# A change to a kernel

A Trainium2 kernel in raw Bass. Each change is traced through the code before it is run; then its result is given, and at the end why.

## The inputs

From the reference program:

~~~python
kernel_name = 'mk_recurrent_d2_jaxref_r8_34a7ce'
~~~

The reference program's inputs, by name, type and shape:

~~~text
L0_attn_x: float32 [4, 1024, 128]
L0_attn_k1: float32 [16, 128]
L0_attn_k2: float32 [16, 128]
L0_attn_k3: float32 [16, 128]
L0_attn_a1: float32 [16, 64, 1]
L0_attn_a2: float32 [16, 64, 1]
L0_attn_b1: float32 [16, 64, 1]
L0_attn_b2: float32 [16, 64, 1]
L0_attn_c: float32 [16, 64, 1]
L0_attn_value_weight: float32 [16, 128, 64]
L0_attn_output_weight: float32 [16, 128, 64]
L0_ffn_norm_w: float32 [128]
L0_ffn_w_macro: float32 [4, 128]
L0_ffn_w_micro: float32 [4, 2, 128]
L0_ffn_w1: float32 [8, 256, 128]
L0_ffn_w2: float32 [8, 128, 256]
L1_attn_rby: float32 [3]
L1_attn_Wq: float32 [128, 128]
L1_attn_bq: float32 [128]
L1_attn_Wk: float32 [128, 128]
L1_attn_bk: float32 [128]
L1_attn_Wv: float32 [128, 128]
L1_attn_bv: float32 [128]
L1_attn_Wo: float32 [128, 128]
L1_attn_bo: float32 [128]
L1_attn_ln_gamma: float32 [128]
L1_attn_ln_beta: float32 [128]
L1_ffn_wqkv: float32 [2, 128, 1536]
L1_ffn_q_scale: float32 [2, 64]
L1_ffn_k_scale: float32 [2, 64]
L1_ffn_wo: float32 [2, 512, 128]
L1_ffn_ln_g: float32 [2, 128]
L1_ffn_ln_b: float32 [2, 128]
L1_ffn_w1: float32 [2, 128, 682]
L1_ffn_b1: float32 [2, 682]
L1_ffn_w2: float32 [2, 341, 128]
L1_ffn_b2: float32 [2, 128]
~~~

## The kernel

This version passes the check below. Parts that the changes do not touch are left out, as marked.

~~~python
from contextlib import ExitStack
import numpy as np
import concourse.bass as bass
from concourse import mybir
from concourse.alu_op_type import AluOpType as ALU
ACT = mybir.ActivationFunctionType
F32 = mybir.dt.float32
BF16 = mybir.dt.bfloat16
I32 = mybir.dt.int32
AX = mybir.AxisListType.X
B, N, W = 4, 1024, 128
P = 128
T = N // P
HALF = 512
# ... lines 15 to 22 left out
H1, DK = 16, 8
GH, NGRP = 4, 4
# ... lines 25 to 30 left out
HALVES = 2 * NGRP
UNITS = HALVES * T
MPH = 32
AHEAD = MPH + 6
CATCH_UP = 8
HL, DL, WIN = 8, 64, 64
INNER = HL * DL
HID = W * 4 * 2 // 3
DEPTH = 2
# ... lines 40 to 49 left out
def build(nc, d, out):
    with ExitStack() as ctx:
# ... lines 52 to 55 left out
        PS = ctx.enter_context(nc.psum_tensor("PS", [P, 8, HALF], F32))
        def pair(i):
            return PS[:, i:i + 2, :].rearrange("p a n -> p (a n)")
        res = {}
        for name, shape, dt in RESIDENT:
            res[name] = sb(name, [P] + list(shape), dt)
        ident, upper, ones = res["ident"], res["upper"], res["ones"]
# ... lines 63 to 72 left out
        cq, ofac, epsr = sc[:, 0:1], sc[:, 1:2], sc[:, 2:3]
        bqc = sc[:, 4:5]
        gam = sb("gam", [P, W])
        x_in = sb("x_in", [P, T, W])
        xf = sb("xf", [P, T, W])
# ... lines 78 to 81 left out
        tmp = sb("tmp", [P, T, W])
        tmp2 = sb("tmp2", [P, T, W])
        xa, s1 = s_at, zz
        xn = xn2
        xT = sb("xT", [P, N])
        st6 = sb("st6", [P, T, 6])
# ... lines 88 to 136 left out
        hs = take([8, HALF])
# ... lines 138 to 153 left out
        xr0, xr0T = xf, x1[:].rearrange("p t w -> p (t w)")
        used[0] = 0
        QS = take([NGRP, 2, N], BF16)
        KS = take([NGRP, 2, N], BF16)
# ... lines 158 to 160 left out
        at = pb_at
        qkf = take([2, N], F32, at); at += 2 * N
        qkr = take([2, N], F32, at); at += 2 * N
        qk3 = take([2, 3, N], BF16, at)
# ... lines 165 to 170 stand in the diff
        used[0] = 0
        kT = take([4, WIN + N])
        qT = take([4, N])
# ... lines 174 to 181 left out
        after = used[0]
        pl = take([3, 2, 4, KEYS])
        pt = take([2, 2, 4, P])
        olT = x_in[:].rearrange("p (q c) n -> p q c n", c=4)
        part = [take([2 * INNER], F32, after + i * 2 * INNER) for i in range(4)]
        hT = take([N], F32, after + 4 * 2 * INNER)
        flat = [v[:].rearrange("p t w -> p (t w)") for v in (tmp, x_in, s_at, tmp2)]
# ... lines 189 to 191 left out
        used[0] = 4 * (WIN + N)
        gl = take([2, HALF])
        hg = take([3, N])
# ... lines 195 to 201 stand in the diff
        l0_names = names[1:names.index("xn2")]
        S = {n: sem(n) for n in names}
        go, x_loaded, out_done, xn_tiles = sem("go"), sem("x_loaded"), sem("out_done"), sem("xn_tiles")
# ... lines 205 to 207 left out
            def link(ins):
                n[0] += 1
                ins.then_inc(s, 1)
                eng.wait_ge(s, n[0])
# ... lines 212 to 225 left out
        for h in range(HALVES):
            for n in range(MPH):
                ring.append(("mx", h, n))
                if n == 1 and 2 <= h:
                    ring.append(("mT", h - 1, 0))
            if h == 0 or h == HALVES - 1:
# ... lines 232 to 244 left out
        def bc(v, shape, axis):
            return v.unsqueeze(axis).broadcast_to(shape)
# ... lines 247 to 251 left out
        def _(sp):
# ... lines 253 to 262 left out
            sp.dma_start(x_in[:], d["x"][0].rearrange("(t p) w -> p t w", p=P)).then_inc(x_loaded, 16)
            sp.sem_inc(S["out_gone"], 1)
            with sp.Fori(0, B) as b:
                x_next = d["x"][bass.ds(b + 1, 1)].rearrange("a (t p) w -> p (a t) w", p=P)
                ob_ = out[bass.ds(b, 1)].rearrange("a (t p) w -> p (a t) w", p=P)
                for i in (0, 2):
                    for qk in range(2):
                        sp.wait_ge(S["bf%d" % (i + 1)], qk + 1)
                        for slot in (K_STACK if qk else Q_STACK)[i]:
                            sp.dma_start((scr_k if qk else scr_q)[:, DK * slot:DK * slot + DK], qk3[:, qk, i, :])\
# ... lines 273 to 279 left out
                def load_max(h):
                    g, hq = h // 2, h % 2
                    sp.wait_ge(S["msp"], h + 1)
                    if h >= 2:
                        sp.wait_ge(S["m_row"], 32 * h)
                    sp.dma_start(scr_m[h % 2].rearrange("i (r c) -> r i c", c=P), msp[0:MPH // 2, h % 2])\
                        .then_inc(S["m_scr"], 16)
                    sp.wait_ge(S["m_scr"], 16 * (h + 1))
                    rows = scr_m[h % 2].rearrange("i (s r n) -> r i s n", r=2, n=HALF)
                    for r in range(2):
                        sp.dma_start(QS[64 * r + STACK:64 * r + STACK + PIECES_M, g, :, HALF * hq:HALF * hq + HALF],
                                     rows[r]).then_inc(S["m_row"], 16)
                def move_out(g):
                    sp.wait_ge(S["on"], 2 * g + 2)
                    for j in range(GH):
                        h = GH * g + j
                        sp.dma_start(o_t[DK * h:DK * h + DK], on[32 * j:32 * j + DK]).then_inc(S["on_moved"], 16)
                        sp.dma_start(den_t[DK * h:DK * h + DK], on[32 * j + DK:32 * j + 2 * DK])\
                            .then_inc(S["on_moved"], 16)
# ... lines 299 to 310 stand in the diff
                    for t in range(T):
                        sp.wait_ge(S["vl"], l * T + t + 1)
                        if l == 0 and t == 0:
# ... lines 314 to 317 left out
                    for t in range(T - 2):
                        shifted = S["hsh%d" % (t % 2)]
                        n = l * (T // 2 - 1) + t // 2
                        sp.wait_ge(S["xf"], 2 * T * l + t + 1)
                        if n:
                            sp.wait_ge(shifted, 32 * n)
                        sp.dma_start(tmp[1:P, t, 64:W], xf[0:P - 1, t, 64:W]).then_inc(shifted, 16)
                        if t == 0:
                            sp.dma_start(tmp[0:1, t, 64:W], d["zero"]).then_inc(shifted, 16)
                        else:
                            sp.dma_start(tmp[0:1, t, 64:W], xf[P - 1:P, t - 1, 64:W]).then_inc(shifted, 16)
                sp.wait_ge(S["xf"], (2 * DEPTH - 1) * T)
                sp.dma_start(x_in[:], x_next).then_inc(x_loaded, 16)
                sp.wait_ge(S["obuf"], 2)
                sp.dma_start(ob_, tmp2[:]).then_inc(out_done, 16)
# ... lines 333 to 341 left out
        def _(pool):
            with pool.Fori(0, B) as b:
# ... lines 344 to 355 left out
                pool.memset(vaug[:, :, :, DK:32], 1.0).then_inc(S["cleared"], 1)
                for k in range(2 * LOOPS):
                    half = slice(T // 2 * (k % 2), T // 2 * (k % 2) + T // 2)
                    for e in range(E - 1):
                        m = E * k + e
                        pool.wait_ge(S["ym"], m + 1)
                        if m:
                            pool.wait_ge(S["z"], m)
# ... lines 364 to 370 stand in the diff
                pool.memset(vz[64:P, 0], 0.0).then_inc(S["cleared"], 1)
                pool.wait_ge(S["cleared"], 3)
                for l in range(DEPTH):
                    for t in range(T + 2):
# ... lines 375 to 379 left out
                        if t >= 2:
                            k = u - 2
                            pool.wait_ge(S["rot"], k + 1)
                            pool.wait_ge(S["rqe"], k + 1)
# ... lines 384 to 399 stand in the diff
            act.wait_ge(S0["dve0"], 1)
            for i in range(2):
# ... lines 402 to 415 left out
            with act.Fori(0, B) as b:
                link = stepper(act, S["act_step"])
                for i in range(2):
                    act.wait_ge(S["xnT_ps"], 4 * i + 4)
                    act.copy(xT[:, i * HALF:i * HALF + HALF], PS[:, 6 + i, :]).then_inc(S["xnT"], 1)
                act.wait_ge(S["clipped"], 1)
                act.activation(ex, cl, ACT.Exp).then_inc(S["ex"], 1)
                def move_v(c):
# ... lines 424 to 427 left out
                    act.copy(vsb[:, c % 2], pair(0)).then_inc(S["vsb"], 1)
                for i in range(2):
                    act.wait_ge(S["xrT_ps"], 4 * i + 4)
                    act.activation(xr0T[:, i * HALF:i * HALF + HALF], PS[:, 6 + i, :], ACT.Identity,
# ... lines 432 to 436 left out
                act.copy(AB3T, pair(4)).then_inc(S["ab3T"], 1)
                act.wait_ge(S["bx_ps"], 1)
                act.copy(bsb[:, 0], pair(6)).then_inc(S["bsb"], 1)
                move_v(1)
                move_v(2)
                for c in range(1, CH):
# ... lines 443 to 445 left out
                    act.copy(bsb[:, c % 2], pair(4)).then_inc(S["bsb"], 1)
# ... lines 447 to 450 left out
                for k in range(2 * LOOPS):
                    for e in range(E):
# ... lines 453 to 468 left out
                        if k in (1, 2) and e == 5:
                            half = slice(T // 2 * ((k + 1) % 2), T // 2 * ((k + 1) % 2) + T // 2)
                            act.wait_ge(S["rt_in"], k + 1)
                            act.activation(re[:, half], re[:, half], ACT.Exp).then_inc(S["rt_ex"], 1)
                        if k == 3 and e == 3:
                            act.wait_ge(S["z"], 3 * E)
                            act.activation(tmp[:, 0:T // 2], zz[:, 0:T // 2], ACT.Silu).then_inc(S["g0"], 1)
                act.wait_ge(S["z"], 4 * E)
                act.activation(tmp[:, T // 2:T], zz[:, T // 2:T], ACT.Silu).then_inc(S["g0"], 1)
                for i in range(2):
                    act.wait_ge(S["xaT_ps"], 4 * i + 4)
                    act.copy(xT[:, i * HALF:i * HALF + HALF], PS[:, i, :]).then_inc(S["xaT"], 1)
                for qk in range(2):
                    act.wait_ge(S["q_ps" if qk == 0 else "k_ps"], 1)
                    if qk == 0:
                        act.activation(qkf[:, 0], pair(2), ACT.Identity, bias=bqc, scale=cq).then_inc(S["qkf"], 1)
                    else:
                        act.activation(qkf[:, 1], pair(4), ACT.Identity, bias=res["bk"][:, 0:1]).then_inc(S["qkf"], 1)
# ... lines 487 to 500 left out
                for n in range(2 * UNITS + 3):
                    if n < 2 * UNITS:
                        act.wait_ge(S["st_ps"], n + 1)
                        if n >= 8:
                            act.wait_ge(S["pv"], n // 2 - 3)
                        act.activation(pb[:, n % 8], pair(2 * (n % 2)), ACT.Exp).then_inc(S["p"], 1)
                    if n >= 16 and n % 16 == 2:
                        h = n // 16 - 1
                        g, hq = h // 2, h % 2
                        act.wait_ge(S["pv"], T * (h + 1))
                        if g and hq == 0:
                            act.wait_ge(S["on_moved"], 128 * g)
                        act.copy(on[:, HALF * hq:HALF * hq + HALF], PS[:, 4, :]).then_inc(S["on"], 1)
                for l in range(DEPTH):
                    for i in range(2):
                        act.wait_ge(S["hT_ps"], 16 * l + 4 * i + 4)
                        act.copy(hT[0:64, i * HALF:i * HALF + HALF], PS[0:64, hT_bank(l, i), :]).then_inc(S["hT"], 1)
                    if l == 0:
                        act.wait_ge(S["cleared"], 3)
                    for t in range(T + 4):
# ... lines 521 to 529 left out
                        if t < T:
# ... lines 531 to 533 left out
                            act.activation(qk_sq[u % 2], pair(2 * (t % 2)), ACT.Square).then_inc(S["sq"], 1)
# ... lines 535 to 564 left out
                    def normed(i):
                        act.wait_ge(S["hT_ps"], 16 * l + 8 + 4 * i + 4)
                        act.activation(xT[:, i * HALF:i * HALF + HALF], PS[:, 1 + i, :], ACT.Identity,
                                       bias=res["ln_b"][:, l:l + 1], scale=res["ln_g"][:, l:l + 1])\
                            .then_inc(S["hT"], 1)
# ... lines 570 to 581 left out
                for i in range(2):
                    act.wait_ge(S["xf"], 2 * T * DEPTH - (T // 2 if i == 0 else 0))
                    act.activation(tmp[:, 4 * i:4 * i + 4], xf[:, 4 * i:4 * i + 4], ACT.Silu).then_inc(S["gfin"], 1)
                meet(act, b)
        @block.vector
        def _(dve):
# ... lines 588 to 594 left out
            def link(ins):
                k0[0] += 1
                ins.then_inc(S0["dve0"], 1)
                dve.wait_ge(S0["dve0"], k0[0])
# ... lines 599 to 660 left out
            def moments(eps, ts):
                a = slice(ts[0], ts[-1] + 1)
                for t in ts:
                    ins = dve.bn_aggr(mv[:, t], st6[:, t])
                link(ins)
                link(dve.tensor_scalar(var[:, a], mv[:, a, 1], eps, None, ALU.add))
                y, t_ = nr_y[:, a], nr_t[:, a]
                link(dve.tensor_scalar(t_.bitcast(I32), var[:, a].bitcast(I32), 1, None, ALU.logical_shift_right))
                link(dve.tensor_scalar(y.bitcast(I32), t_.bitcast(I32), -1.0, RSQRT_SEED, ALU.mult, ALU.add))
            def newton(ts):
                a = slice(ts[0], ts[-1] + 1)
                v, y, t_ = var[:, a], nr_y[:, a], nr_t[:, a]
                link(dve.scalar_tensor_tensor(t_, y, -0.5, y, ALU.mult, ALU.mult))
                link(dve.tensor_tensor(t_, t_, v, ALU.mult))
                link(dve.scalar_tensor_tensor(y, t_, 1.5, y, ALU.add, ALU.mult))
            def offsets(ts):
                a = slice(ts[0], ts[-1] + 1)
                link(dve.scalar_tensor_tensor(nmr[:, a], mv[:, a, 0], -1.0, nr_y[:, a], ALU.mult, ALU.mult))
            def norm_scales(src, eps, ts=range(T)):
                for t in ts:
                    ins = dve.bn_stats(st6[:, t], src[:, t])
                link(ins)
                moments(eps, ts)
                for _ in range(3):
                    newton(ts)
                offsets(ts)
            def norm_apply(src, dst, done, ts=range(T)):
# ... lines 688 to 696 stand in the diff
            with dve.Fori(0, B) as b:
                link = stepper(dve, S["dve_step"])
                def rms_scales(src, dst, ts):
                    a = slice(ts[0], ts[-1] + 1)
                    for t in ts:
                        ins = dve.tensor_tensor_reduce(dst[:, t], src[:, t], src[:, t], 1.0, 0.0, ALU.mult, ALU.add,
# ... lines 703 to 706 left out
                def rms_apply(src, dst, ts):
                    for t in ts:
                        dve.tensor_scalar(dst[:, t], src[:, t], nr_y[:, t:t + 1], None, ALU.mult).then_inc(S["xr"], 1)
# ... lines 710 to 712 left out
                def route_in(r, a):
# ... lines 714 to 719 left out
                    link(dve.tensor_tensor(emac, mac, bc(rsm[:, a, 0], [P, nt, NG], 2), ALU.subtract))
                    dve.tensor_tensor(emic, mic, bc(rsm[:, a, 1:5], [P, nt, NG, EPG], 3), ALU.subtract)\
# ... lines 722 to 736 left out
                    link(dve.tensor_tensor(c2, c2, bc(res["before"][:], sq4, 1), ALU.mult))
# ... lines 738 to 787 left out
                for c in range(CH):
                    dve.wait_ge(S["x_ps"], c + 1)
                    dve.wait_ge(S["vsb"], c + 1)
                    dve.tensor_tensor(pair(2), vsb[:, c % 2], pair(2), ALU.mult).then_inc(S["cv"], 1)
# ... lines 792 to 800 left out
                    dve.tensor_tensor(oT[:, c % 2], sm[:, c % 2], pair(4), ALU.mult).then_inc(S["t1"], 1)
# ... lines 802 to 807 left out
                def last_z(k):
                    half = slice(T // 2 * (k % 2), T // 2 * (k % 2) + T // 2)
# ... lines 810 to 812 left out
                    dve.tensor_tensor(zz[:, half], zz[:, half], ym[:, m % 4], ALU.add).then_inc(S["z"], 1)
                def gate(hf):
                    half = slice(T // 2 * hf, T // 2 * hf + T // 2)
# ... lines 816 to 818 left out
                    ts = range(T // 2 * hf, T // 2 * hf + T // 2)
                    norm_scales(x1, 1e-5, ts)
                    norm_apply(x1, xn2, S["xn2"], ts)
                for k in range(2 * LOOPS):
                    for e in range(E):
                        m = E * k + e
                        half = slice(T // 2 * (k % 2), T // 2 * (k % 2) + T // 2)
# ... lines 826 to 833 left out
                        if k in (1, 2):
                            nh = (k + 1) % 2
                            ts = range(T // 2 * nh, T // 2 * nh + T // 2)
# ... lines 837 to 852 left out
                dve.tensor_tensor(xa[:], xn2[:], pe_tok[:], ALU.add).then_inc(S["xa"], 1)
# ... lines 854 to 856 left out
                for i in range(2):
                    dve.wait_ge(S["v1_ps"], 1)
                    dve.wait_ge(S["cleared"], 1)
                    dve.tensor_tensor(vaug[:, 4 * i:4 * i + 4, :, 0:DK],
                                      PS[:, 6 + i, :].rearrange("p (t h c) -> p t h c", t=4, c=DK),
                                      bc(res["bv"].rearrange("p (h c) -> p h c", c=DK), [P, 4, H1, DK], 1), ALU.add)\
# ... lines 863 to 866 left out
                def max_rows(h):
                    rows = slice(0, MPH // 2)
# ... lines 869 to 872 left out
                    link(dve.tensor_copy(msp[rows, h % 2, 0], m_ps))
                    dve.tensor_tensor(msp[rows, h % 2, 1], m_ps, msp[rows, h % 2, 0], ALU.subtract)\
                        .then_inc(S["msp"], 1)
                for h in range(HALVES):
                    for n in range(MPH):
                        t, hf, j = n // 8, n // 2 % 2, n // 4 % 2 * 2 + n % 2
                        dve.wait_ge(S["mx_ps"], h * MPH + n + 1)
                        dve.tensor_reduce(mxp[:, h % 2, j, t, hf:hf + 1], PS[:, ring_bank("mx", h, n), :], AX, ALU.max)\
                            .then_inc(S["mx"], 1)
                        if n == 2 and h >= 2:
                            max_rows(h - 1)
                    dve.wait_ge(S["mx"], (h + 1) * MPH)
                    link(dve.tensor_reduce(mneg[:, h % 2], mxp[:, h % 2].rearrange("p j t f -> p (j t) f"),
                                           AX, ALU.max))
                    dve.tensor_scalar(mneg[:, h % 2], mneg[:, h % 2], -1.0, None, ALU.mult).then_inc(S["mneg"], 1)
# ... lines 888 to 893 stand in the diff
                        dve.memset(hT[64:P, 0:1], 0.0).then_inc(S["hT_late"], 1)
                    dve.wait_ge(S["hT_ps"], 16 * l + 4 * i + 4)
                    n = HALF - i
                    dve.tensor_copy(hT[64:P, HALF * i + 1:HALF * i + 1 + n], PS[64:P, hT_bank(l, i), 0:n])\
# ... lines 898 to 912 stand in the diff
                        u = l * T + t
                        dve.wait_ge(S["qkv_ps"], u + 1)
# ... lines 915 to 918 left out
                        qk_ps = pair(2 * (t % 2))
                        shape = [P, 2, HL, DL]
                        dve.tensor_tensor(qk_a[u % 4].rearrange("p (q h c) -> p q h c", q=2, c=DL),
                                          qk_ps.rearrange("p (q h c) -> p q h c", q=2, c=DL),
                                          bc(rot_c[:, l, t], shape, 2), ALU.mult)
                        for hf in range(2):
# ... lines 925 to 927 left out
                            ins = dve.tensor_tensor(o, v, bc(w, [P, 2, HL, DL // 2], 2), ALU.mult)
                        ins.then_inc(S["rotb"], 1)
                    for t in range(T + 1):
# ... lines 931 to 936 stand in the diff
                            dve.tensor_reduce(ssq[:, k], qk_sq[(u - 1) % 2].rearrange("p (h c) -> p h c", c=DL),
                                              AX, ALU.add).then_inc(S["ssq"], 1)
                        if 2 <= t and t % 2 == 0:
# ... lines 940 to 944 left out
                            link(dve.reciprocal(y, w))
# ... lines 946 to 948 left out
                    def own_half(t):
                        dve.wait_ge(S["xf"], 2 * T * l + t + 1)
                        dve.tensor_copy(tmp[:, t, 0:64], xf[:, t, 0:64]).then_inc(S["hcp_v"], 1)
                    def late_stats(t):
# ... lines 953 to 957 left out
                        return dve.bn_stats(st6[:, t], tmp[:, t])
                    for u in range(T + 6):
                        n = T * l + u
                        if 2 <= u <= T + 1:
                            m = n - 2
                            dve.wait_ge(S["p_exp"], 8 * (m + 1))
                            link(dve.reciprocal(rl[:, m % 3], sl[:, m % 3]))
                            v = pl[:, m % 3]
                            dve.tensor_tensor(v, v, bc(rl[:, m % 3], [P, 2, 4, KEYS], 3), ALU.mult).then_inc(S["pn"], 1)
# ... lines 967 to 975 left out
                        if u >= 6:
                            t = u - 6
                            dve.wait_ge(S["ol_ps"], l * T + t + 1)
                            dve.tensor_tensor(xf[:, t], xs[:, t], PS[:, 7, 0:W], ALU.add).then_inc(S["xf"], 1)
# ... lines 980 to 991 left out
                                norm_apply(tmp, s_at, S["ffn_tile"], LO)
                                late_stats(4)
                        if 3 <= u <= T + 2:
# ... lines 995 to 1000 left out
                            if u == T + 2:
                                newton(LO)
# ... lines 1003 to 1005 left out
                    dve.tensor_copy(tmp[:, T - 2:T, 64:W], PS[:, 0, 0:W].rearrange("p (t c) -> p t c", t=2))\
# ... lines 1007 to 1009 left out
                    moments(1e-5, HI)
                    for _ in range(3):
                        newton(HI)
                    offsets(HI)
                    def gated(v):
# ... lines 1015 to 1019 left out
                        dve.scalar_tensor_tensor(hg[0:m, i, HALF * hf:HALF * hf + HALF], PS[0:m, 5 + n % 2, :],
                                                 res["b1a"][0:m, l * 3 + i:l * 3 + i + 1], gl[0:m, n % 2], ALU.add, ALU.mult)\
                            .then_inc(S["hg"], 1)
                    def last_add(i):
                        dve.wait_ge(S["y2_ps"], 2 * l + i + 1)
                        v = tmp2[:, 4 * i:4 * i + 4].rearrange("p t w -> p (t w)")
# ... lines 1026 to 1060 stand in the diff
                    dve.wait_ge(S["gfin"], i + 1)
                    link(dve.tensor_tensor(tmp[:, 4 * i:4 * i + 4], tmp[:, 4 * i:4 * i + 4], s1[:, 4 * i:4 * i + 4], ALU.mult))
                    dve.tensor_tensor(tmp2[:, 4 * i:4 * i + 4], tmp[:, 4 * i:4 * i + 4], x1[:, 4 * i:4 * i + 4], ALU.add)\
# ... lines 1064 to 1066 left out
        def _(pe):
            def mm(o, w, v, start=True, stop=True, **kw):
                return pe.matmul(o, w, v, start=start, stop=stop, **kw)
            pe.wait_ge(S0["w_loaded"], 16 * len(RESIDENT))
            for i in range(2):
                for c in range(CH):
                    n = i * CH + c
                    pe.wait_ge(S0["sn"], n + 1)
                    for t in range(T):
                        ins = mm(PS[:, i, H0 * t:H0 * t + H0], sinb[:, n % 2, P * t:P * t + P], res["c_blk"][:, c],
# ... lines 1077 to 1079 left out
            def transposes(src, bank, ready, done, base=0, ts=range(T)):
                for t in ts:
                    if ready:
                        pe.wait_ge(S[ready], base + t + 1)
                    pe.transpose(PS[:, bank + (t - ts[0]) // 4, P * (t % 4):P * (t % 4) + P], src[:, t], ident[:])\
                        .then_inc(S[done], 1)
            with pe.Fori(0, B) as b:
# ... lines 1087 to 1089 left out
                for t in range(T):
                    ins = mm(PS[:, 4, 48 * t:48 * t + 48], xT[:, P * t:P * t + P], res["k123"][:])
# ... lines 1092 to 1099 left out
                def spread(bank, at, v, c, done):
# ... lines 1101 to 1103 left out
                    ins.then_inc(S[done], 1)
# ... lines 1105 to 1112 left out
                mm(PS[:, 5, 0:T * H0], ones[:], rsum, start=False).then_inc(S["den_ps"], 1)
# ... lines 1114 to 1158 left out
                def up(k, c):
                    hf = k % 2
                    up_free(up_at["up", k, c])
                    src = xr0T if k < 2 else xT
                    mm(PS[:, up_bank("up", k, c), :], res["w1e"][:, P * c:P * c + P],
                       src[:, HALF * hf:HALF * hf + HALF]).then_inc(S["up_ps"], 1)
# ... lines 1165 to 1185 left out
                for k in range(2 * LOOPS):
                    if k >= 2:
                        pe.wait_ge(S["xrT"], k + 1)
                    for e in range(E):
                        if k in (1, 2) and e == 3:
                            up_free(up_at["xT", k + 1, 0])
                            hf = (k + 1) % 2
                            for t in range(T // 2):
                                pe.wait_ge(S["xr"], 4 + 4 * k + t + 1)
                                pe.transpose(PS[:, up_bank("xT", k + 1, 0), P * t:P * t + P],
                                             tmp2[:, T // 2 * hf + t], ident[:]).then_inc(S["xrT_ps"], 1)
# ... lines 1197 to 1208 left out
                pe.wait_ge(S["xa"], 1)
# ... lines 1210 to 1217 left out
                for t in range(T):
                    ins = mm(PS[:, 6 + t // 4, W * (t % 4):W * (t % 4) + W], xT[:, P * t:P * t + P], res["wv"][:])
# ... lines 1220 to 1222 left out
                def ring_free(i):
                    if ring_last[i]:
                        kind, h, n = ring_last[i]
                        if kind == "mx":
                            pe.wait_ge(S["mx"], MPH * h + n + 1)
                        else:
                            pe.wait_ge(S["msp"], h + 1)
                def maxima(lo, hi):
                    for m in range(lo, min(hi, MPH * HALVES), 2):
                        h, n = m // MPH, m % MPH
# ... lines 1233 to 1236 left out
                        for r in range(2):
                            ring_free(ring_at["mx", h, n + r])
                        q0 = HALF * hq + P * t
                        for r in range(2):
                            rows = slice(64 * r, 64 * r + STACK)
                            mm(PS[:, ring_bank("mx", h, n + r), :], QS[rows, g, s, q0:q0 + P],
                               KS[rows, g, s, HALF * hf:HALF * hf + HALF], tile_position=(64 * r, 0))\
                                .then_inc(S["mx_ps"], 1)
                        for k in (h - 1, h):
                            if ring_at.get(("mT", k, 0)) == ring_at["mx", h, n + 1] + 1:
                                ring_free(ring_at["mT", k, 0])
                                pe.wait_ge(S["mneg"], k + 1)
                                pe.transpose(PS[0:MPH // 2, ring_bank("mT", k, 0), 0:P], mneg[:, k % 2], ident[:])\
# ... lines 1250 to 1255 stand in the diff
                        u, st = n // 2, n % 2
                        h, kt = u // T, u % T
                        g, hq = h // 2, h % 2
# ... lines 1259 to 1262 left out
                            pe.wait_ge(S["p"], n - 1)
                        for r in range(2):
                            rows = slice(64 * r, 64 * r + STACK + PIECES_M)
# ... lines 1266 to 1271 stand in the diff
                        if i == 0:
                            pe.wait_ge(S["p"], 2 * u + 2)
                        if k == 0 and i == 0 and h:
                            pe.wait_ge(S["on"], h)
                        for j in range(GH):
                            c = HALF * (j % 2) + HALF // 2 * i
                            ins = mm(PS[32 * j:32 * j + 32, 4, HALF // 2 * i:HALF // 2 * i + HALF // 2],
                                     vaug[:, k, GH * (h // 2) + j], pb[:, (2 * u + j // 2) % 8, c:c + HALF // 2],
                                     start=(k == 0 and i == 0), stop=(k == T - 1), tile_position=(0, 32 * j),
                                     skip_group_check=True)
                        if i == 1:
# ... lines 1283 to 1289 stand in the diff
                for l in range(DEPTH):
                    xs = xn2 if l == 0 else xf
# ... lines 1292 to 1297 stand in the diff
                        u = l * T + t
                        if t >= 2:
                            pe.wait_ge(S["vl"], u - 1)
                        w = res["wqkv"][:, l]
                        for i, bank in enumerate((2 * (t % 2), 2 * (t % 2) + 1, 4 + t % 2)):
                            ins = mm(PS[:, bank, :], hT[:, P * t:P * t + P], w[:, HALF * i:HALF * i + HALF])
                        ins.then_inc(S["qkv_ps"], 1)
                    def kq(t):
                        u = l * T + t
                        for i in range(2):
# ... lines 1308 to 1310 left out
                            for c in range(4):
                                ins = pe.transpose(PS[:, 6 + i, P * c:P * c + P],
                                                   qk_a[u % 4][:, HALF * i + P * c:HALF * i + P * c + P], ident[:])
                            ins.then_inc(S["kq_ps"], 1)
                    def scores(t):
# ... lines 1316 to 1318 left out
                        for r in range(2):
                            for b2 in range(2):
                                first = 0 if t == 0 and b2 == 0 else 1
                                mm(PS[64 * b2:64 * b2 + 64, 2 * (n % 2) + r, :].rearrange("p (c k) -> p c k", k=KEYS),
                                   identb[64 * r:64 * r + 64, 64 * r:64 * r + 64],
                                   bc(band[64 * r:64 * r + 64, first], [64, 4, KEYS], 1), stop=False,
                                   tile_position=(64 * r, 64 * b2))
                        for c in range(4):
                            for b2 in range(2):
                                for r in range(2):
                                    rows = slice(64 * r, 64 * r + 64)
                                    w = P * t + WIN * b2
                                    ins = mm(PS[64 * b2:64 * b2 + 64, 2 * (n % 2) + r, KEYS * c:KEYS * c + KEYS],
                                             qT[rows, c, w:w + WIN], kT[rows, c, w:w + KEYS], start=False,
                                             stop=(c == 3), tile_position=(64 * r, 64 * b2))
                        ins.then_inc(S["s_lps"], 1)
                    for t in range(T + 3):
                        if t == 0:
                            pe.wait_ge(S["hT"], 4 * l + (1 if l else 2))
                            pe.wait_ge(S["hT_late"], 3 * l + (2 if l else 3))
                        if t == 3:
                            pe.wait_ge(S["hT"], 4 * l + 2)
                            pe.wait_ge(S["hT_late"], 3 * l + 3)
                        if t < T:
                            qkv(t)
# ... lines 1344 to 1353 stand in the diff
                    scores(0)
                    for u in range(T + 4):
                        n = T * l + u
                        if u + 1 < T:
                            scores(u + 1)
                        if 3 <= u <= T + 2:
# ... lines 1360 to 1367 left out
                            for c in range(4):
                                for b2 in range(2):
                                    for r in range(2):
                                        h = 2 * c + r
                                        ins = mm(PS[64 * r:64 * r + 64, 6, P * c + 64 * b2:P * c + 64 * b2 + 64],
                                                 (vl if b2 else vz)[:, t, DL * h:DL * h + DL],
                                                 pt[:, m % 2, r, c, 64 * b2:64 * b2 + 64], tile_position=(0, 64 * r))
                            ins.then_inc(S["o_lps"], 1)
                        if 2 <= u <= T + 1:
                            m = n - 2
                            pe.wait_ge(S["pn"], m + 1)
                            for r in range(2):
                                if m:
                                    pe.wait_ge(S["ptd" if r else "pt"], m)
                                for c in range(4):
                                    ins = pe.transpose(PS[:, 4 + r, P * c:P * c + P], pl[:, m % 3, r, c], ident[:])
                                ins.then_inc(S["pt_ps"], 1)
                        if 4 <= u <= T + 3:
# ... lines 1386 to 1388 left out
                            pe.wait_ge(S["xf"], 2 * T * l + t)
# ... lines 1390 to 1396 left out
                    pe.wait_ge(S["xf"], (2 * l + 1) * T - 1)
                    last_shift(T - 2, 0)
                    transposes(s_at, 1, "ffn_tile", "hT_ps", T * l, LO)
                    pe.wait_ge(S["xf"], (2 * l + 1) * T)
                    last_shift(T - 1, 64).then_inc(S["sh_ps"], 1)
                    def first(v):
# ... lines 1403 to 1405 left out
                        for part, bank, done, read in ((HID, 3, "g_ps", "gl"), (0, 5, "a_ps", "hg")):
                            if n >= 2:
                                pe.wait_ge(S[read], n - 1)
                            mm(PS[0:m, bank + n % 2, :], res["wf1"][:, l, part + c:part + c + m],
                               xT[:, HALF * hf:HALF * hf + HALF]).then_inc(S[done], 1)
# ... lines 1411 to 1420 left out
                    pe.wait_ge(S["hT"], 4 * l + 3)
# ... lines 1422 to 1424 left out
                    transposes(s_at, 2, "ffn_tile", "hT_ps", T * l, HI)
                    first(2)
                    second(1)
                    pe.wait_ge(S["hT"], 4 * l + 4)
# ... lines 1429 to 1434 left out
                    if l < DEPTH - 1:
                        pe.wait_ge(S["xf"], (2 * l + 1) * T + T // 2)
# ... lines 1437 to 1452 left out
def constants():
# ... lines 1454 to 1476 left out
    half = np.arange(0, DL, 2).astype(f)
# ... lines 1478 to 1548 left out
~~~

## The check

Each version is built for the chip and then run in the instruction-level simulator with its race detector on. The run must end, and the outputs must be finite and agree with the reference within bounds. A version can fail by a data race, a semaphore race, a deadlock, NaN or inf, wrong values, a read of memory that it has not written, or a refusal by the build. The simulator fills memory that was never written with NaN and refuses most reads of bytes that still belong to an earlier tile.

## Change 1, to the kernel above

~~~diff
--- before.py
+++ after.py
@@ -165,6 +165,9 @@
         on = tmp[:].rearrange("p t w -> p (t w)")
         den_t = tmp2[:].rearrange("p t w -> p (t w)")
         o_t = xT[:]
+        MOVED = DK * GH * (NGRP - 1)
+        tok_o = x_in[:, :, 0:32].rearrange("p t (j d) -> p t j d", d=DK)
+        tok_r = x_in[:, :, 32:32 + GH]
         mxp = take([2, GH, T // 2, 2])
         mneg = take([2, MPH // 2])
         msp = take([2, PIECES_M, P], BF16)
@@ -195,7 +198,7 @@
         names = """out_gone xnT_ps xnT lg clipped ex c3 c3T_ps c3T rs den_ps ab ab3 ab3T_ps ab3T v_ps vsb x_ps cv sm bx_ps bsb ax_ps t1 ub o s_ps s
         xr xrT_ps xrT rt rt_read rt_in rt_ex up_ps hs y ym z g0 xn2
         xa xaT_ps xaT q_ps k_ps v1_ps qkf bf1 r1 bf2 bf3 vaug scr_w qs_loaded0 qs_loaded1 qs_loaded2 qs_loaded3 mx_ps mx mneg mT_ps msp m_scr m_row
-        st_ps p pv on on_moved otn xab op_ps x2 s1
+        st_ps p pv on on_moved ot_ps tn ob_ps otn xab op_ps op_rd x2 s1
         sh_ps hsh0 hsh1 hcp_v hT_ps hT hT_late qkv_ps sq rotb rqe qkr kq_ps kq vl s_lps ml p_exp pn ssq ssq_ok rq0 rot vz ptd pt_ps pt o_lps olT ol_ps xf
         ffn_tile g_ps a_ps gl hg y2_ps xb gfin obuf
         cleared dve_step act_step arrive""".split()
@@ -299,12 +302,13 @@
                 load_group(0)
                 load_group(1)
                 for h in range(HALVES):
+                    if h == HALVES - 1:
+                        move_out(NGRP - 2)
                     load_max(h)
                     if h in (0, 2):
                         load_group(2 + h // 2)
-                    if h >= 3 and h % 2 == 1:
+                    if h >= 3 and h % 2 == 1 and h < HALVES - 1:
                         move_out((h - 3) // 2)
-                move_out(NGRP - 1)
                 for n in l0_names:
                     sp.sem_clear(S[n])
                 for l in range(DEPTH):
@@ -364,7 +368,7 @@
                         src = xn if k < 2 and e == 0 else zz
                         pool.tensor_tensor(zz[:, half], src[:, half], ym[:, m % 4], ALU.add).then_inc(S["z"], 1)
                 pool.wait_ge(S["xaT_ps"], T)
-                pool.tensor_tensor(xa[:], xa[:], bc(res["bo"][:], [P, T, W], 1), ALU.add).then_inc(S["xab"], 1)
+                pool.tensor_tensor(s1[:], xa[:], bc(res["bo"][:], [P, T, W], 1), ALU.add).then_inc(S["xab"], 1)
                 pool.wait_ge(S["on"], HALVES)
                 pool.memset(kT[:, :, 0:WIN], 0.0).then_inc(S["cleared"], 1)
                 pool.wait_ge(S["cleared"], 2)
@@ -384,16 +388,16 @@
                             v = qk_a[k % 4][:, INNER:].rearrange("p (h c) -> p h c", c=DL)
                             pool.tensor_tensor(v, v, bc(rq[:, t - 2, HL:], [P, HL, DL], 2), ALU.mult)\
                                 .then_inc(S["qkr"], 1)
-                    if l == 0:
+                    pool.wait_ge(S["xf"], (2 * l + 1) * T)
+                    pool.wait_ge(S["hT"], 4 * l + 4)
+                    pool.tensor_tensor(tmp2[:], xf[:], bc(res["b2f"][:, l], [P, T, W], 1), ALU.add)\
+                        .then_inc(S["xb"], 1)
+                    if l == DEPTH - 1:
                         pool.wait_ge(S["x2"], T)
                         pool.tensor_tensor(s1[:], s1[:], bc(gam[:], [P, T, W], 1), ALU.mult).then_inc(S["s1"], 1)
                         pool.wait_ge(S["s1"], 1)
                         pool.tensor_tensor(s1[:], s1[:], bc(res["ln_beta"][:], [P, T, W], 1), ALU.add)\
                             .then_inc(S["s1"], 1)
-                    pool.wait_ge(S["xf"], (2 * l + 1) * T)
-                    pool.wait_ge(S["hT"], 4 * l + 4)
-                    pool.tensor_tensor(tmp2[:], xf[:], bc(res["b2f"][:, l], [P, T, W], 1), ALU.add)\
-                        .then_inc(S["xb"], 1)
                 meet(pool, b)
         @block.scalar
         def _(act):
@@ -688,9 +692,6 @@
                 for t in ts:
                     dve.tensor_scalar(dst[:, t], src[:, t], nr_y[:, t:t + 1], nmr[:, t:t + 1],
                                       ALU.mult, ALU.add).then_inc(done, 1)
-            def layer_norm(src, dst, eps, done):
-                norm_scales(src, eps)
-                norm_apply(src, dst, S[done])
             dve.wait_ge(x_loaded, 16)
             norm_scales(x_in, 1e-5)
             norm_apply(x_in, xn, xn_tiles)
@@ -888,6 +889,23 @@
                     if h == 0 or h == HALVES - 1:
                         max_rows(h)
                 dve.wait_ge(S["msp"], HALVES)
+                def token_norm(i):
+                    dve.wait_ge(S["ot_ps"], i + 1)
+                    v = PS[:, 6 + i, :].rearrange("p (t j c) -> p t j c", t=T // 2, c=32)
+                    ts = slice(4 * i, 4 * i + 4)
+                    link(dve.reciprocal(tok_r[:, ts], v[:, :, :, DK]))
+                    dve.scalar_tensor_tensor(tok_o[:, ts], v[:, :, :, 0:DK], ofac,
+                                             bc(tok_r[:, ts], [P, T // 2, GH, DK], 3), ALU.mult, ALU.mult)\
+                        .then_inc(S["tn"], 1)
+                def rows_back(i):
+                    dve.wait_ge(S["ob_ps"], i + 1)
+                    dve.tensor_copy(o_t[MOVED:P, HALF * i:HALF * i + HALF], PS[MOVED:P, 6 + i, :]).then_inc(S["otn"], 1)
+                dve.wait_ge(S["on_moved"], 128 * (NGRP - 1))
+                link(dve.reciprocal(den_t[0:MOVED], den_t[0:MOVED]))
+                dve.scalar_tensor_tensor(o_t[0:MOVED], o_t[0:MOVED], ofac[0:MOVED], den_t[0:MOVED], ALU.mult, ALU.mult)\
+                    .then_inc(S["otn"], 1)
+                token_norm(0)
+                rows_back(0)
                 dve.wait_ge(S["on"], HALVES)
                 def shifted_half(l, i):
                     if i == 0:
@@ -898,15 +916,12 @@
                         .then_inc(S["hT_late"], 1)
                 shifted_half(0, 0)
                 shifted_half(0, 1)
-                dve.wait_ge(S["on_moved"], 128 * NGRP)
-                link(dve.reciprocal(den_t, den_t))
-                dve.scalar_tensor_tensor(o_t, o_t, ofac, den_t, ALU.mult, ALU.mult).then_inc(S["otn"], 1)
-                dve.wait_ge(S["op_ps"], 1)
-                dve.wait_ge(S["xab"], 1)
-                link(dve.tensor_tensor(tmp.rearrange("p t w -> p (t w)"), pair(6), xa.rearrange("p t w -> p (t w)"),
-                                       ALU.add))
-                layer_norm(tmp, s1, epsr, "x2")
-                dve.wait_ge(S["x2"], T)
+                token_norm(1)
+                def take_sum():
+                    dve.wait_ge(S["op_ps"], 1)
+                    dve.wait_ge(S["xab"], 1)
+                    v = s1.rearrange("p t w -> p (t w)")
+                    dve.tensor_tensor(v, pair(6), v, ALU.add).then_inc(S["op_rd"], 1)
                 for l in range(DEPTH):
                     xs = xn2 if l == 0 else xf
                     def rotate(t):
@@ -931,6 +946,10 @@
                         u = l * T + t
                         if t < T:
                             rotate(t)
+                        if l == 0 and t == 0:
+                            rows_back(1)
+                        if l == 0 and t == 1:
+                            take_sum()
                         if t >= 1:
                             k = t - 1
                             dve.wait_ge(S["sq"], u)
@@ -1026,35 +1045,36 @@
                         o = xf[:, 4 * i:4 * i + 4].rearrange("p t w -> p (t w)")
                         dve.tensor_tensor(o, v, PS[:, 7 * i, :], ALU.add).then_inc(S["xf"], T // 2)
                     end = l == DEPTH - 1
+                    side, side_eps = (x_in, 1e-5) if end else (s1, epsr)
                     gated(0)
                     norm_apply(tmp, s_at, S["ffn_tile"], HI)
                     gated(1)
                     gated(2)
                     if end:
                         dve.wait_ge(x_loaded, b * 16 + 32)
-                        dve.wait_ge(S["ffn_tile"], T * DEPTH)
-                        for t in range(T):
-                            ins = dve.bn_stats(st6[:, t], x_in[:, t])
-                        link(ins)
-                        moments(1e-5, range(T))
+                    else:
+                        dve.wait_ge(S["op_rd"], 1)
+                    dve.wait_ge(S["ffn_tile"], T * (l + 1))
+                    for t in range(T):
+                        ins = dve.bn_stats(st6[:, t], side[:, t])
+                    link(ins)
+                    moments(side_eps, range(T))
                     gated(3)
                     dve.wait_ge(S["xb"], l + 1)
                     last_add(0)
-                    if end:
-                        newton(range(T))
+                    newton(range(T))
                     gated(4)
-                    if end:
-                        newton(range(T))
+                    newton(range(T))
                     gated(5)
-                    if end:
-                        newton(range(T))
-                        offsets(range(T))
-                    else:
+                    newton(range(T))
+                    offsets(range(T))
+                    if not end:
                         shifted_half(l + 1, 0)
                     last_add(1)
                     if end:
                         norm_apply(x_in, xn, xn_tiles)
                     else:
+                        norm_apply(s1, s1, S["x2"])
                         shifted_half(l + 1, 1)
                 dve.wait_ge(S["s1"], 2)
                 for i in range(2):
@@ -1250,6 +1270,20 @@
                                     .then_inc(S["mT_ps"], 1)
                 def ahead(n):
                     return AHEAD + 2 * n + min(2 * (n // 3), CATCH_UP)
+                def to_tokens(i):
+                    pe.wait_ge(S["on"], HALVES - 1 + i)
+                    if i == 0:
+                        pe.wait_ge(S["mx"], MPH * HALVES)
+                        pe.wait_ge(S["msp"], HALVES)
+                    for t in range(4 * i, 4 * i + 4):
+                        ins = pe.transpose(PS[:, 6 + i, P * (t % 4):P * (t % 4) + P], on[:, P * t:P * t + P], ident[:])
+                    ins.then_inc(S["ot_ps"], 1)
+                def to_rows(i):
+                    pe.wait_ge(S["tn"], i + 1)
+                    for t in range(4 * i, 4 * i + 4):
+                        ins = mm(PS[MOVED:P, 6 + i, P * (t % 4):P * (t % 4) + P], x_in[:, t, 0:32], ident[:],
+                                 tile_position=(0, MOVED))
+                    ins.then_inc(S["ob_ps"], 1)
                 maxima(0, ahead(0))
                 for n in range(2 * UNITS + 3):
                     if n < 2 * UNITS:
@@ -1266,6 +1300,10 @@
                             ins = mm(PS[:, 2 * (n % 2) + r, :], KS[rows, g, st, P * kt:P * kt + P],
                                      QS[rows, g, st, HALF * hq:HALF * hq + HALF], tile_position=(64 * r, 0))
                         ins.then_inc(S["st_ps"], 1)
+                    if n == 2 * UNITS - 12:
+                        to_tokens(0)
+                    if n == 2 * UNITS - 3:
+                        to_rows(0)
                     if n >= 3:
                         u, i = (n - 3) // 2, (n - 3) % 2
                         h, k = u // T, u % T
@@ -1283,7 +1321,7 @@
                             ins.then_inc(S["pv"], 1)
                 pe.wait_ge(S["p"], NGRP * T * GH)
                 def out_products():
-                    pe.wait_ge(S["otn"], 1)
+                    pe.wait_ge(S["otn"], 3)
                     for t in range(T):
                         ins = mm(PS[:, 6 + t // 4, W * (t % 4):W * (t % 4) + W], o_t[:, P * t:P * t + P], res["wo1"][:])
                     ins.then_inc(S["op_ps"], 1)
@@ -1292,6 +1330,7 @@
                     if l == 0:
                         pe.wait_ge(S["xn2"], T)
                         transposes(xn2, 1, None, "hT_ps")
+                        to_tokens(1)
                     if l == 0:
                         pe.wait_ge(S["on"], HALVES)
                     def qkv(t):
@@ -1344,10 +1383,12 @@
                         if l and t == 0:
                             pe.wait_ge(S["xf"], 2 * T * l)
                             transposes(xf, 6, None, "hT_ps", ts=HI)
+                        if l == 0 and t == 0:
+                            to_rows(1)
                         if l == 0 and t == 1:
                             out_products()
-                        if t == 2 and l == 0:
-                            pe.wait_ge(S["x2"], T)
+                        if l == 0 and t == 3:
+                            pe.wait_ge(S["op_rd"], 1)
                         if t >= 3:
                             kq(t - 3)
                     pe.wait_ge(S["kq"], 2 * T * (l + 1))
~~~

### Trace

1. Hunks in order.
- Views: `MOVED`, `tok_o`, `tok_r` in `x_in`.
- Names: `ot_ps tn ob_ps op_rd` added.
- SP: `move_out(2)` goes before `load_max(7)`; `move_out(3)` is gone.
- Pool: the biased sum goes to `s1`; gamma/beta move to the last layer, after `xb`.
- DVE: `layer_norm` is gone. `token_norm`, `rows_back` and `take_sum` are added, and the side statistics now run in both layers.
- PE: `to_tokens` and `to_rows` use banks 6 and 7; `otn` is awaited at 3; `op_rd` replaces `x2` before `kq(0)`.

2. Constants. `MOVED = 8*4*3 = 96`, so SP moves heads 0 to 11 into rows 0..95 and group 3 owns rows 96..127. `vaug` fills 8 value columns and 24 ones columns per head, so each 32-row block of `on` holds 8 outputs and 24 denominators. All 128 rows of `on` are written. After a transpose, column 32j+c of a token is row c of head j. `v[:, :, :, DK]` is therefore a denominator, and `x_in[:, t, 0:32]` is (j d), giving row 96+8j+d of `o_t`. That matches `DK * h` with h = 12+j.

3. Could SP's new order deadlock? `move_out(2)` needs `on` >= 6. ACT makes it at n=98, after half 5. `load_max(7)` feeds half 7, whose scores begin at n=112. Nothing up to n=98 needs half 7's rows. ACT's copy for h=6 waits for `on_moved` 384, which three groups times 128 supply. DVE's 384 is the complete total, so no partial DMA count can meet it. Closed.

4. SP now clears `l0_names` without waiting for `on` 8. `move_out(2)` still waits for `on` 6 and `load_max(7)` for `msp` 8. The waits on the cleared names precede `xa` on ACT, PE and DVE, which attention depends on. Pool's last z wait precedes its own z increment, and ACT needs z = 4E. Closed on the printed lines.

5. `to_tokens(0)`: UNITS=64, so it runs at n=116. `on` 7 is made by ACT at n=114 after `pv` 56, which PE issues at n=114 (n-3=111, u=55). PE already awaited `on` 7 at n=115. `ahead(116)=38+232+8=278` exceeds 256, so the maxima are issued; `mx` 256 and `msp` 8 follow from DVE. Those waits retire DVE's reads of the maxima ring in bank 6. Scores use banks 0..3 and PV bank 4, so there is no bank overlap. ACT's last `on` copy writes columns 512.. while this reads columns 0..511.

6. `to_rows(0)` at n=125 waits for `tn` 1. DVE reaches it after `msp` 8, `on_moved` 384 and `ot_ps` 1, none depending on PE beyond n=116. The matmul overwrites quadrant 3 of bank 6 only after `tn` says DVE finished reading. K is 128, M is 32 and the output starts at 96, matching `tile_position=(0, 96)`. `rows_back(0)` waits for `ob_ps` 1 and copies 32 partitions from 96, a legal quadrant.

7. The second half. PE transposes xn2 into banks 1 and 2, then `to_tokens(1)` uses bank 7 after `on` 8. DVE runs both shifted halves, then `token_norm(1)`. PE issues `qkv(0)`, then `to_rows(1)`. DVE does `rotate(0)` and `rows_back(1)`, making `otn` 1+1+1 = 3. At t=1 PE issues `qkv(1)` before `out_products`, so `rotate(1)` can proceed; `take_sum` follows. At t=3 PE awaits `op_rd` before `kq(0)` rewrites banks 6 and 7. No cycle appears.

8. Do rotated buffers overwrite live data? The assignment of `flat` to `qk_a` is left out. Taken in the printed order, tmp is first overwritten after `qkv_ps` 1, which follows `to_tokens(1)` on PE. x_in follows `qkv_ps` 2, after `to_rows(1)`. s_at comes at t=2, after `take_sum` waited for `xab`. tmp2's denominators were consumed earlier on DVE. This order closes; another cannot be judged from the printed lines.

9. Is `s1 = zz` live when Pool writes it early? `xaT_ps` 8 follows xa, which follows both gates and ACT's Silu reads of zz. Every byte of s1 is written under `xab` before `take_sum` reads it, and its in-place add has identical input and output patterns. PSUM supplies one input only, as the Trainium skill's PSUM page requires.

10. Side statistics. At l=0 DVE waits for `op_rd` 1 and `ffn_tile` 8, so the HI normalisation has finished with st6, mv and nr_y. Three `newton` calls and `offsets` are linked before `norm_apply(s1, s1, ...)`. `last_add`, `gated` and `shifted_half` do not print a write to those statistics. It makes `x2` 8; Pool waits for 8 in layer 1, and the final gate waits for `s1` 2. In layer 1 many linked instructions precede the next statistics. Closed.

11. Pool order: `xb` at l=0 no longer follows `x2`, and has its own `xf` 8 and `hT` 4 waits. DVE needs `xb` 1 for `last_add(0)`, while `x2` comes later in the same layer. Keeping gamma ahead of `xb` would have been a cycle; moving it to l=1 avoids that.

12. Operand legality. `tok_r[:, ts]` broadcast has three free dimensions with steps (128, 1, 0), which do not merge, in a `scalar_tensor_tensor` with a pointer scalar. The Trainium skill's page on DVE scalar operands says the three-3-D-pattern tensor-tensor layout has no immediates, but does not give the layout of this instruction. Printed uses of it have at most two free dimensions. A refusal is possible, not shown. Other operands are whole fp32 words with quadrant starts; `ofac[0:MOVED]` matches 96 partitions.

13. Forecast: every handover counts out. The riskiest new access is PE overwriting bank 6 and 7 rows that DVE has just read, closed by `pe.wait_ge(S["tn"], i + 1)`. The remaining doubts are the three-dimensional broadcast operand and the unseen aliases. A pass is expected.

Verdict before the run: it passes the check (chance of passing: 72 in 100).

### Result

The version was refused by the build.

~~~text
AssertionError: scalar_tensor_tensor: in1 lowers to [[1024, 128], [128, 4], [1, 4], [0, 8]], which has 3 free dimensions of more than one element; the compiler back end takes at most two besides the partition dimension (contiguous dimensions merge: slice or rearrange the operand so that they do, or issue one scalar_tensor_tensor per outer index) (the compiler back end: "ScalarTensorTensor instruction requires 2D or 3D inputs")
  line 1587, in kernel: build(nc, d, out)
  line 590, in build: @block.vector
  line 907, in _: token_norm(0)
  line 897, in token_norm: dve.scalar_tensor_tensor(tok_o[:, ts], v[:, :, :, 0:DK], ofac,
~~~

## Trying a fix

Step 12 named this operand: the refused `in1` is `bc(tok_r[:, ts], ...)`, free pattern `[128, 4], [1, 4], [0, 8]`. The change's `tok_r` line sets the step 128. The repair packs the reciprocals, so token step 4 merges with head count 4.

~~~diff
--- before.py
+++ after.py
@@ -168,5 +168,5 @@
         MOVED = DK * GH * (NGRP - 1)
         tok_o = x_in[:, :, 0:32].rearrange("p t (j d) -> p t j d", d=DK)
-        tok_r = x_in[:, :, 32:32 + GH]
+        tok_r = x_in[:, 0, 32:32 + T * GH].rearrange("p (t j) -> p t j", j=GH)
         mxp = take([2, GH, T // 2, 2])
         mneg = take([2, MPH // 2])
~~~

With token step 4, `in1` becomes `[1, 16], [0, 8]`: two free dimensions. `in0` merges to `[32, 16], [1, 8]`, and the output to `[128, 4], [1, 32]`. The 32 reciprocals occupy columns 32..63 of token tile 0, clear of `tok_o` in columns 0..31 and inside `x_in`, so no space is added. The remaining risk is a fault hidden behind the build refusal, mainly in aliases whose lines are left out; a pass is still likelier. Chance of passing: 77 in 100.

The patched version failed with a data race.

~~~text
RaceCondition: Single-core race (core 0)
WRITE(s_at) without proper synchronization with prior op READ(s_at) which is Pool instruction #50, but this WRITE is only synchronized with Pool instructions through #49.
Prior Instruction I-605 :  PL TensorTensor wait:S[xaT_ps]>=8 out=[dt.float32@zz_set:[[1024, 128], [1, 1024]]] in=[dt.float32@s_at_set:[[1024, 128], [1, 1024]], dt.float32@bo_set:[[128, 128], [0, 8], [1, 128]]] op=AluOpType.add  update:S[xab]++1
Current Instruction I-3379 : DVE TensorTensor out=[dt.float32@s_at_set:[[1024, 128], [64, 16], [1, 32]]] in=[dt.float32@PS_set+32:[[4096, 128], [64, 16], [1, 32]], dt.float32@rot_s_set:[[2048, 128], [64, 2], [0, 8], [1, 32]]] op=AluOpType.mult 
~~~

### A second try, on top of the first

The first fault is gone: the build accepts the packed `tok_r`, and a data race that the refusal hid now shows. The READ is Pool's biased sum, I-605, which reads `s_at` as `xa`, writes `s1` (`zz_set`) and raises `xab`. The WRITE, I-3379, is a DVE multiply from `PS_set+32` by `rot_s` from its start, so likely the first `rotate(0)` at layer 0, whose left-out lines put a product into `s_at` already then. DVE is synchronized with Pool only through #49; the read is #50. The change moved `dve.wait_ge(S["xab"], 1)` from before the layer loop into `take_sum`, which runs after `rotate(1)`. Step 8 of the trace placed the overwrite at t=2. The wait must precede every rotation; placed after `token_norm(1)`, it also still precedes the sum.

~~~diff
--- before.py
+++ after.py
@@ -918,7 +918,7 @@
                 shifted_half(0, 1)
                 token_norm(1)
+                dve.wait_ge(S["xab"], 1)
                 def take_sum():
                     dve.wait_ge(S["op_ps"], 1)
-                    dve.wait_ge(S["xab"], 1)
                     v = s1.rearrange("p t w -> p (t w)")
                     dve.tensor_tensor(v, pair(6), v, ALU.add).then_inc(S["op_rd"], 1)
~~~

Count 1 of `xab` comes from the very read in the message, so every later DVE write of `s_at` is ordered after it; `take_sum` stays covered by program order. Pool raises `xab` after `xaT_ps` 8 and before its wait for `on` 8, so the earlier wait closes no cycle. The remaining risk is another alias in left-out lines: likely `tmp` and `x_in` are overwritten only after `qkv_ps`, which follows PE's reads of them. Chance of passing: 80 in 100.

The patched version passed the check.

The passing run confirms both patches together: the build takes the packed `tok_r`, and no race is left in that run. It was not run on a chip. The early wait cures the race. "The wait must precede every rotation" is too strong: it must precede the first write of `s_at`. Which rotation that is, and the `tmp` and `x_in` aliases, were inferred over left-out lines.

## Why change 1 failed

Two rules decide. The first comes from the build's message: `scalar_tensor_tensor` takes at most two free dimensions of more than one element after merging. The old call kept to it, because `o_t` and `den_t` are flat views.

The second is that a write must be ordered after an earlier read of the same bytes by another engine. Before the change DVE waited for `xab` ahead of the layer loop, so every rotation was covered.

On a chip. The build refuses this version, so no program exists and nothing reaches a chip.

The trace in hindsight. Step 12 reached the right operand, observed that the printed uses of this instruction have at most two free dimensions, and yet said only "A refusal is possible, not shown". That contrast deserved more weight than 72 in 100 gave it. The step also left out the merges in `v` and `tok_o[:, ts]`, which leave two free dimensions each and so single out `in1`.

Step 8 took an order of `flat` that the left-out lines do not show and put `s_at` at t=2. The race run contradicts this, because a DVE write at t=2 would have followed the `xab` wait in `take_sum`, and "every handover counts out" in step 13 was false. The racing product reads `rot_s`, while the printed DVE product into `qk_a` multiplies by `rot_c`, so the step's link of `flat` to `qk_a` is in doubt as well. Step 8 did say that another order could not be judged. The diff gave a firmer warning that step 1 did not list: the `xab` wait left its place before the loop, so every write between the old place and the new one had to be shown free of `s_at`, or the wait kept early. The patched version keeps it early. The counts in steps 3 and 5, such as `ahead(116)` = 278, recount correctly.

To carry over. When a change adds a `scalar_tensor_tensor` on sliced or broadcast views, write each operand as [step, count] pairs, merge the contiguous ones and count what remains. More than two free dimensions of more than one element is refused, and a step-0 broadcast behind a strided slice easily makes the third. When a change moves a wait later, check every read and write that it used to precede, buffers under other names included.
